# A change to a kernel

A Trainium2 kernel in raw Bass. Each change is traced through the code before it is run; then its result is given, and at the end why.

## The inputs

The reference program's inputs, by name, type and shape:

~~~text
x: float32 [8, 64, 256]
ctx_1024: float32 [8, 1024, 256]
mask_BxSxS2_ik1: int32 [8, 64, 1024]
L0_xattn_w_q: float32 [256, 256]
L0_xattn_w_k: float32 [256, 256]
L0_xattn_w_v: float32 [256, 256]
L0_xattn_w_o: float32 [256, 256]
L0_xattn_b_q: float32 [256]
L0_xattn_b_k: float32 [256]
L0_xattn_b_v: float32 [256]
L0_xattn_b_o: float32 [256]
L0_attn_log_dt: float32 [256, 1]
L0_attn_inv_w_real: float32 [256, 16]
L0_attn_w_imaginary: float32 [256, 16]
L0_attn_B: float32 [256, 16, 2]
L0_attn_P: float32 [1, 256, 16, 2]
L0_attn_C: float32 [256, 16, 2]
L0_attn_D: float32 [256]
L0_ffn_keys: float32 [16, 256]
L0_ffn_w1: float32 [16, 1024, 256]
L0_ffn_b1: float32 [16, 1024]
L0_ffn_w2: float32 [16, 256, 1024]
L0_ffn_b2: float32 [16, 256]
L0_ffn_rw: float32 [16, 256]
L0_ffn_rb: float32 [16]
L1_xattn_gamma: float32 [256]
L1_xattn_beta: float32 [256]
L1_attn_W_in: float32 [1024, 256]
L1_attn_W_out: float32 [256, 512]
L1_attn_W_sB: float32 [16, 512]
L1_attn_W_sC: float32 [16, 512]
L1_attn_W_sD1: float32 [128, 512]
L1_attn_W_sD2: float32 [512, 128]
L1_attn_conv_w: float32 [512, 1, 4]
L1_attn_conv_b: float32 [512]
L1_attn_A_param: float32 [512, 16]
L1_attn_D_param: float32 [512]
L1_ffn_gate_w: float32 [8, 256]
L1_ffn_wg: float32 [8, 128, 256]
L1_ffn_wu: float32 [8, 128, 256]
L1_ffn_wd: float32 [8, 256, 128]
L1_ffn_sg: float32 [128, 256]
L1_ffn_su: float32 [128, 256]
L1_ffn_sd: float32 [256, 128]
~~~

## The kernel

This version passes the check below. Parts that the changes do not touch are left out, as marked.

~~~python
from contextlib import ExitStack
import concourse.bass as bass
import numpy as np
from concourse import mybir
F32 = mybir.dt.float32
F32R = mybir.dt.float32r
I32 = mybir.dt.int32
ACT = mybir.ActivationFunctionType
ALU = mybir.AluOpType
AX = mybir.AxisListType
P = 128
B, S, D = 8, 64, 256
KEYS = 1024
TOK = B * S
TC = TOK // P
DC = D // P
# ... lines 17 to 24 left out
E1, TOP1 = 9, 2
ROUTED1 = E1 - 1
# ... lines 27 to 43 left out
FB = 3
# ... lines 45 to 52 left out
HALVES = (slice(0, TOK // 2), slice(TOK // 2, TOK))
# ... lines 54 to 103 left out
def build(nc, d, out):
    ctx = ExitStack()
    with ctx:
# ... lines 107 to 125 left out
        X = sb("common", "X", [P, TC, D])
        xn = sb("common", "xn", [P, TC, D])
        xnT = sb("common", "xnT", [P, DC, TOK])
# ... lines 129 to 154 left out
        q_part = [sb("phase", f"q_{n}", [P, STACKS, TOK], F32R) for n in ("hi", "lo")]
# ... lines 156 to 211 left out
        w2_lo = [nc.alloc_sbuf_tensor_at(f"w2_lo{k}", [P, EW // 2], F32R, offset=at + EW * 2) for k, at in enumerate(raw_at)]
# ... lines 213 to 224 left out
        conv_act = sb("phase", "conv_act", [P, DC, TOK])
# ... lines 226 to 237 left out
        earlier = sb("common", "earlier", [P, P + 1])
# ... lines 239 to 243 left out
        bc_rows = nc.dram_tensor("bc_rows", (2, NSTATE, TOK), F32, kind="Internal").ap()
# ... lines 245 to 265 left out
        BCbc = sb("phase", "BCbc", [P, 2, NSTATE, TOK])
        Bbc, Cbc = BCbc[:, 0], BCbc[:, 1]
        aT = sb("phase", "aT", [P, CC, TOK])
        gT = sb("phase", "gT", [P, CC, TOK])
        delta = sb("phase", "delta", [P, CC, TOK])
        drive = sb("phase", "drive", [P, CC, TOK])
        gated_sum = sb("phase", "gated_sum", [P, TOK])
        units = {"conv": place["phase"]}
        a_pad = sb("phase", "a_pad", [P, CC, B, S + KER - 1])
        a_last = [a_pad[:].rearrange("p c b s -> p (c b s)")[:, k * TOK:(k + 1) * TOK] for k in range(KER - 1)]
        conv_acc = sb("phase", "conv_acc", [P, CC, TOK])
        units["end"] = place["phase"]
        bc = sb("stage", "bc", [2 * NSTATE, TOK])
        lowT = sb("stage", "lowT", [P, TOK])
        acc = lowT
        inject = [sb("stage", f"inject{k}", [P, GS, TOK]) for k in range(2)]
        shown = [sb("stage", f"shown{k}", [P, GS, TOK]) for k in range(2)]
# ... lines 283 to 290 left out
        wf = [nc.alloc_sbuf_tensor_at(f"wf{n}", [P, FW], F32, offset=raw_at1[n]) for n in range(E1)]
        f_lo = [nc.alloc_sbuf_tensor_at(f"f_lo{n}", [P, FW], F32R, offset=raw_at1[n]) for n in range(E1)]
        f_hi = [nc.alloc_sbuf_tensor_at(f"f_hi{n}", [P, FW], F32R, offset=hi_at1[n]) for n in range(E1)]
        place["phase"] = top + NSTATE * TOK * 4
        x1_hi = sb("phase", "x1_hi", [P, DC, TOK], F32R)
        x1_lo = sb("phase", "x1_lo", [P, DC, TOK], F32R)
        act_f = [sb("phase", f"act_f{k}", [P, TOK]) for k in range(FB)]
        hid_f = [sb("phase", f"hid_f{k}", [P, TOK]) for k in range(FB)]
        hid_hi = [sb("phase", f"hid_hi{k}", [P, TOK], F32R) for k in range(FB)]
        hid_lo = [sb("phase", f"hid_lo{k}", [P, TOK], F32R) for k in range(FB)]
        assert place["phase"] <= top + 2 * NSTATE * TOK * 4
# ... lines 302 to 307 left out
        gate1 = sb("phase", "gate1", [P, TC, E1])
        banks = ctx.enter_context(nc.psum_tensor("banks", [P, 8, 512], F32))
        def pb(i):
            return banks[:, i, :] if isinstance(i, int) else banks[:, bass.ds(i, 1), :].rearrange("p a n -> p (a n)")
# ... lines 312 to 331 left out
        out_done, x_updated = sem("out_done"), sem("x_updated")
# ... lines 333 to 371 left out
        c_landed = raw_loaded[2:2 + SPLIT_ROWS]
        first_tap, exp_soft, projected = (sem(n) for n in ("first_tap", "exp_soft", "projected"))
        out1_done = sem("out1_done")
        logits1_done, centred1, gate1_exp, gate1_ready = (sem(n) for n in ("logits1_done", "centred1", "gate1_exp", "gate1_ready"))
        f_hi_ready, f_lo_ready, x1_hi_ready, x1_lo_ready, gu_done, gu_free, silu1_ready, hid_ready = (
            sem(n) for n in ("f_hi_ready", "f_lo_ready", "x1_hi_ready", "x1_lo_ready", "gu_done", "gu_free", "silu1_ready", "hid_ready"))
        hid_hi_ready, hid_lo_ready, down1_done, combined1 = (
            sem(n) for n in ("hid_hi_ready", "hid_lo_ready", "down1_done", "combined1"))
        def a_held(h, m):
            at = (m % 2) * TOK // 2 if h == 0 else 0
            return pb(A_BANKS[h][m])[:, at:at + TOK // 2]
        def silus(h, m):
            return CC * h + (A_SECOND if h else A_FIRST).index(m) + 1
        def lagged(y, a, k):
            y, a = (of.rearrange("p (b s) -> p b s", b=HALF_B) for of in (y, a))
            return y[:, :, KER - 1 - k:], a[:, :, 0:S - (KER - 1 - k)]
        def starts(m):
            return delta[:, m, :].rearrange("p (b s) -> p b s", b=B)[:, :, 0:1]
        def plain(i):
            return i < PLAIN or i >= COLD
        def up_bank(n):
            late = n - COLD * UNITS
            return pb(UP_BANKS[n % len(UP_BANKS)] if late < 0 else LAST_UP_BANKS[late % len(LAST_UP_BANKS)])
        def raw_loads(k):
            return 16 * len(range(k, TILES, WB))
        def y_stores(k):
            return 16 * len(range(k, COLD, YB))
        def norm_of(k, t):
            return TC * (k - 1) + t + 1
        def piece_at(b, step, last=False):
            return 8 * b + (3 + step - sum(last and step > at for at in NEXT_KEYS_AT))
# ... lines 403 to 409 stand in the diff
            sp.dma_start(X[:], d["x"].rearrange("(c p) n -> p c n", p=P)).then_inc(loaded["x"], 16)
            sp.dma_start(table[:], d["table"]).then_inc(loaded["table"], 16)
            sp.dma_start(first[:], d["first"]).then_inc(loaded["first"], 16)
            sp.dma_start(ctx_raw[:], d["ctxT"][0]).then_inc(ctx_loaded, 16)
            sp.dma_start(rows[:], d["rows"]).then_inc(loaded["rows"], 16)
            sp.dma_start(later[:], d["later"]).then_inc(loaded["later"], 16)
            sp.dma_start(b2[:], d["b2"]).then_inc(loaded["b2"], 16)
            with sp.Fori(0, B - 1) as n:
                sp.wait_ge(ctx_lo_ready, DC * n + DC)
                sp.dma_start(ctx_raw[:], d["ctxT"][bass.ds(n + 1, 1)].rearrange("a p c n -> p (a c) n")).then_inc(ctx_loaded, 16)
            def expert(i):
                if i < E0:
                    of = d["w0"][i]
                else:
                    if i == E0:
                        sp.wait_ge(slots_ready, 2)
                    e = sp.value_load(owner[0:1, i - E0:i - E0 + 1], min_val=0, max_val=E0 - 1)
                    of = d["w0"][bass.ds(e, 1)].rearrange("a p n -> p (a n)")
                sp.dma_start(raw[i % WB][:], of).then_inc(raw_loaded[i % WB], 16)
            def context_T(p):
                sp.dma_start(ctxT2[p][:], d["ctxT"][2 * p:2 * p + 2].rearrange("b p c n -> p b c n"))\
                    .then_inc(ctxT2_loaded[p], 16)
            def context_N(p):
                sp.dma_start(ctxN2[p][:], d["ctxN"][2 * p:2 * p + 2].rearrange("b p k n -> p b k n"))\
                    .then_inc(ctxN2_loaded[p], 16)
            for k, pieces in enumerate((piece_at(B - 2, VALUES_AT[-1]), 8 * B)):
                sp.wait_ge(proj_done, pieces)
                expert(k + 1)
            sp.wait_ge(x_updated, 1)
            sp.wait_ge(pads_ready, 1)
            sp.dma_start(x_slots.rearrange("(p a) n -> p (a n)", p=P).rearrange("p (k n) -> p k n", k=8), over(zero[:], 8, 1))\
# ... lines 441 to 445 left out
            sp.wait_ge(x_updated, 2)
            def masks(of):
                for m in of:
# ... lines 449 to 474 left out
            sp.wait_ge(x_updated, 3)
            context_T(3)
            context_N(3)
            sp.wait_ge(x_updated, 4)
# ... lines 479 to 485 left out
            for k, landed in enumerate((rows_landed, c_landed)):
# ... lines 487 to 491 left out
            for n in range(EARLY_F, E1):
                expert1(n)
            for h in range(2):
                sp.wait_ge(x_updated, LAYERS + h)
                sp.dma_start(out.rearrange("(c p) n -> p c n", p=P)[:, 2 * h:2 * h + 2, :], X[:, 2 * h:2 * h + 2, :]).then_inc(stored, 16)
            sp.wait_ge(stored, 32)
        @block.gpsimd
        def _(pool):
# ... lines 500 to 520 left out
            def context_low(b, k, parts=range(DC)):
                for c in parts:
                    pool.wait_ge(ctx_hi_ready, DC * b + (c + 1))
                    nc.gpsimd.tensor_tensor(ctx_lo[k][:, c, :], ctx_raw[:, c, :], ctx_hi[k][:, c, :].bitcast(F32), ALU.subtract)\
                        .then_inc(ctx_lo_ready, 1)
            def filter_taps():
                N, MN = DC * NSTATE, [P, MODES, DC * NSTATE]
                mul, add, sub = ALU.mult, ALU.add, ALU.subtract
# ... lines 529 to 647 left out
                nc.gpsimd.tensor_tensor(taps[:, 0, :], taps[:, 0, :], part(later, LATER, "D"), add).then_inc(taps_ready, 1)
# ... lines 649 to 654 left out
            for j, n in enumerate(("wk", "wv")):
                pool.wait_ge(w_hi_ready, j + 1)
                nc.gpsimd.tensor_tensor(w_kv[j][1][:], part(first, FIRST, n).rearrange("p (c n) -> p c n", c=DC),
                                        w_kv[j][0][:].bitcast(F32), ALU.subtract).then_inc(w_lo_ready, 1)
# ... lines 659 to 682 left out
            pool.wait_ge(x_updated, 1)
# ... lines 684 to 699 left out
            def down_low(i):
                for h in range(2):
                    pool.wait_ge(w2_hi_ready, w2_before + 2 * i + h + 1)
                    cols = slice(h * EW // 4, (h + 1) * EW // 4)
                    nc.gpsimd.tensor_tensor(w2_lo[i % WB][:, cols], raw[i % WB][:, EW // 2:][:, cols], w2_hi[i % 2][:, cols].bitcast(F32),
                                            ALU.subtract).then_inc(w2_lo_ready, 1)
# ... lines 706 to 742 left out
            for h, cols in enumerate(HALVES):
# ... lines 744 to 775 left out
            def split_low1(n):
                pool.wait_ge(f_hi_ready, n + 1)
                nc.gpsimd.tensor_tensor(f_lo[n][:], wf[n][:], f_hi[n][:].bitcast(F32), ALU.subtract).then_inc(f_lo_ready, 1)
# ... lines 779 to 783 left out
            for n in range(EARLY_HI, E1):
                split_low1(n)
        @block.scalar
        def _(act):
            def transposed(k):
                act.wait_ge(xt_done, 2 * k - 1)
                nc.scalar.activation(xnT[:, 0, :], pb(0), ACT.Copy).then_inc(xt0_ready, 1)
            def token_high(k, in_banks, to, ready, low_ready):
                for c in range(DC):
                    act.wait_ge(xt_done, 2 * k - 5 + c)
                    nc.scalar.activation(to[:, c, :], pb(in_banks[c]), ACT.Copy).then_inc(ready, 1)
                act.wait_ge(low_ready, 1)
                nc.scalar.activation(xnT[:, 0, :], pb(in_banks[0]), ACT.Copy).then_inc(xt0_ready, 1)
            def context_high(b, k):
                act.wait_ge(ctx_loaded, 16 * b + 16)
                for c in range(DC):
                    nc.scalar.activation(ctx_hi[k][:, c, :], ctx_raw[:, c, :], ACT.Copy).then_inc(ctx_hi_ready, 1)
            def key_piece(piece, c, half, bank=4):
                act.wait_ge(proj_done, piece)
                for g in range(2):
                    at = slice(64 * g, 64 * g + 64)
                    nc.scalar.activation(k_stack[at, DC * c + g, half * 512:(half + 1) * 512], pb(bank)[at, :], ACT.Identity,
                                         bias=part(first, FIRST, "bk")[at, c:c + 1]).then_inc(k_hi_ready, 1)
            def batch(b, par, last):
                for i in range(8):
# ... lines 809 to 819 left out
                    elif not (isinstance(b, int) and b == 0):
# ... lines 821 to 823 left out
            def second_half(b, i):
                c, j = divmod(i, PAIRS)
                act.wait_ge(t_done, 16 * b + 2 * i + 2)
                nc.scalar.activation(probsT[c][:, KC // 2:KC, j, :], pb(6).rearrange("p (k n) -> p k n", n=P),
                                     ACT.Copy).then_inc(pt1_ready, 1)
            act.wait_ge(loaded["first"], 16)
            for j, n in enumerate(("wk", "wv")):
                nc.scalar.activation(w_kv[j][0][:], part(first, FIRST, n).rearrange("p (c n) -> p c n", c=DC), ACT.Copy)\
# ... lines 832 to 838 left out
            for half in range(2):
                key_piece(half + 1, 0, half, FIRST_BANKS[half])
# ... lines 841 to 850 left out
            for c in range(DC):
                nc.scalar.activation(xnT[:, c, 0:FRONT], pb(c)[:, 0:FRONT], ACT.Copy).then_inc(front_ready, 1)
            for c in range(DC):
                act.wait_ge(conv_ready, c + 1)
                nc.scalar.activation(conv_act[:, c, 0:FRONT], pb(FRONT_BANKS[c])[:, 0:FRONT], ACT.Silu).then_inc(silu_ready, 1)
            act.wait_ge(xt_done, 3)
            nc.scalar.activation(xnT[:, 0, FRONT:], pb(0)[:, FRONT:], ACT.Copy).then_inc(xt0_ready, 1)
            act.wait_ge(conv_ready, DC + 1)
            nc.scalar.activation(conv_act[:, :, FRONT:], pb(REST_BANK)[:, 0:DC * P].rearrange("p (c n) -> p c n", c=DC), ACT.Silu)\
                .then_inc(silu_ready, 1)
            def take_tokens(p, first, banks):
                act.wait_ge(early_turned, first + p + 1)
                nc.scalar.activation(xnT[:, :, p * P:(p + 1) * P], pb(banks[p])[:, 0:DC * P].rearrange("p (c n) -> p c n", c=DC),
                                     ACT.Copy).then_inc(early_ready, 1)
# ... lines 865 to 871 left out
            def down_high(i, h):
# ... lines 873 to 876 left out
                cols = slice(h * EW // 4, (h + 1) * EW // 4)
                nc.scalar.activation(w2_hi[i % 2][:, cols], raw[i % WB][:, EW // 2:][:, cols], ACT.Copy).then_inc(w2_hi_ready, 1)
            def take_spread(k):
                act.wait_ge(spread_turned, share_before + k + 1)
                nc.scalar.activation(spreadT[k][:], pb(SUM_BANKS[0]).rearrange("p (t n) -> p t n", t=TC), ACT.Copy).then_inc(spreadT_ready, 1)
            def take_gates():
                act.wait_ge(gate_turned, 1)
                nc.scalar.activation(gateT[:], pb(SUM_BANKS[0])[0:E0, :].rearrange("e (t n) -> e t n", t=TC), ACT.Copy).then_inc(gateT_ready, 1)
            def take_last(i):
                act.wait_ge(down_done, UNITS * (i + 1))
                act.wait_ge(y_stored[i % YB], 16 * (i // YB))
                nc.scalar.activation(y_tile[i % YB][:], pb(DOWN_BANKS[i % 2])[:, 0:D], ACT.Copy).then_inc(last_taken, 1)
# ... lines 889 to 921 left out
            def turned_half(p, half, ready):
                act.wait_ge(turned2, 2 * p + 1 + half)
                if p >= 2:
                    act.wait_ge(mixed_done, p - 1)
                nc.scalar.activation(probsT2[p % 2][:, half * KC // 2:(half + 1) * KC // 2, :], pb(4 + half).rearrange("p (k n) -> p k n", n=P),
                                     ACT.Copy).then_inc(ready, 1)
# ... lines 928 to 935 left out
            def take_turned(cols, k):
                act.wait_ge(early_turned, 2 * TC + k + 1)
                for c in range(DC):
                    nc.scalar.activation(xnT[:, c, cols], pb(c)[:, cols], ACT.Copy).then_inc(early_ready, 1)
            def tap_first(h, m):
                act.wait_ge(ag_done, CC + m + 1 if h else (m | 1) + 1)
                nc.scalar.activation(conv_acc[:, m, HALVES[h]], a_held(h, m), ACT.Identity, scale=conv_w[:, m, KER - 1:KER],
                                     bias=part(later, LATER, "conv_b")[:, m:m + 1]).then_inc(first_tap, 1)
                if m == CC - 1:
                    for k in range(KER - 1):
                        last = nc.scalar.activation(a_last[k][:, HALVES[h]], a_held(h, m), ACT.Copy, scale=conv_w[:, m, k:k + 1])
                    last.then_inc(a_ready, 1)
            def silu_a(h, m):
# ... lines 949 to 952 left out
                nc.scalar.activation(aT[:, m, HALVES[h]], conv_acc[:, m, HALVES[h]], ACT.Silu).then_inc(a_silu, 1)
            conv_w = part(later, LATER, "conv_w").rearrange("p (c k) -> p c k", c=CC)
            take_turned(HALVES[0], 0)
            tap_first(0, 0)
            tap_first(0, 1)
            take_turned(slice(TOK - 2 * P, TOK - P), 1)
# ... lines 959 to 961 left out
            nc.scalar.activation(xnT[:, 0, TOK - P:TOK], pb(0)[:, TOK - P:TOK], ACT.Copy).then_inc(xt0_ready, 1)
# ... lines 963 to 973 left out
            nc.scalar.activation(lowT[:], pb(LOW_BANK), ACT.Copy).then_inc(low_ready, 1)
            act.wait_ge(bc_done, 1)
            nc.scalar.activation(bc[:], pb(BC_BANK)[0:2 * NSTATE, :], ACT.Copy).then_inc(bc_ready, 1)
# ... lines 977 to 991 left out
            def decays(m, g):
# ... lines 993 to 996 left out
                    act.wait_ge(shown_ready, n - 1)
                elif n == 1:
                    act.wait_ge(relu_ready, CC)
                for s in range(GS):
                    at = NSTATE * m + GS * g + s
                    last = nc.scalar.activation(two(HELD_BANKS[g % 2])[:, s * TOK:(s + 1) * TOK], delta[:, m, :], ACT.Copy,
                                                scale=exp_a[:, at:at + 1])
                last.then_inc(decay_ready, 1)
            def silu_g(m):
                act.wait_ge(gates_done, m + 1)
                nc.scalar.activation(gT[:, m, :], pb(GATE_BANK), ACT.Silu).then_inc(g_ready, 1)
            def split_high1(n):
                s, earlier_count = wf_loaded[n]
                act.wait_ge(s, earlier_count + 16)
                nc.scalar.activation(f_hi[n][:], wf[n][:], ACT.Copy).then_inc(f_hi_ready, 1)
            act.wait_ge(expa_ready, 1)
            for g in range(GROUPS):
                decays(0, g)
                if g == 1:
                    for m in range(1, CC):
                        exp_of_step(m)
                if g == 2:
                    for m in range(1, CC):
                        log_of_step(m)
            silu_g(0)
            for m in range(1, CC):
                for g in range(GROUPS):
                    decays(m, g)
                    if GROUPS * m + g in SPLIT1_AT:
                        split_high1(SPLIT1_AT[GROUPS * m + g])
                    if g == 4:
# ... lines 1028 to 1034 stand in the diff
                    act.wait_ge(hid_ready, n - FB + 1)
                nc.scalar.activation(act_f[k][:], pb(2 * k), ACT.Silu).then_inc(silu1_ready, 1)
                act.wait_ge(hid_ready, n + 1)
                if n >= FB:
                    act.wait_ge(down1_done, n - FB + 1)
                nc.scalar.activation(hid_hi[k][:], hid_f[k][:], ACT.Copy).then_inc(hid_hi_ready, 1)
                if n == 0:
                    act.wait_ge(centred1, 1)
# ... lines 1043 to 1048 stand in the diff
            def norm_stats(k, t):
                nc.vector.bn_stats(stats[:, t, :], X[:, t, :]).then_inc(stats_ready, 1)
            def norm_moments(k, t):
                dve.wait_ge(stats_ready, norm_of(k, t))
                nc.vector.bn_aggr(moments[:, t, :], stats[:, t, :]).then_inc(moments_ready, 1)
            def norm_variance(k, t):
                dve.wait_ge(moments_ready, norm_of(k, t))
                nc.vector.tensor_scalar_add(vareps[:, t:t + 1], moments[:, t, 1:2], EPS).then_inc(var_ready, 1)
            def norm_tile(k, t):
                dve.wait_ge(rstd_ready, norm_of(k, t))
                nc.vector.tensor_scalar(xn[:, t, :], X[:, t, :], moments[:, t, 0:1], rstd[:, t:t + 1],
                                        ALU.subtract, ALU.mult).then_inc(xn_ready, 1)
            def layer_norm(k):
                for i in range(TC + 3):
                    for stage, do in enumerate((norm_stats, norm_moments, norm_variance, norm_tile)):
                        if 0 <= i - stage < TC:
                            do(k, i - stage)
            def norm_begin(k, t):
                norm_stats(k, t)
                norm_moments(k, t)
                norm_variance(k, t)
            def transposed(k):
                dve.wait_ge(xt_done, 2 * k)
                nc.vector.tensor_copy(xnT[:, 1, :], pb(1)).then_inc(xt1_ready, 1)
            def token_low(k, in_banks, high, high_ready, to, ready):
                for c in range(DC):
                    dve.wait_ge(high_ready, c + 1)
                    nc.vector.tensor_tensor(to[:, c, :], pb(in_banks[c]), high[:, c, :].bitcast(F32), ALU.subtract).then_inc(ready, 1)
                nc.vector.tensor_copy(xnT[:, 1, :], pb(in_banks[1])).then_inc(xt1_ready, 1)
            dve.wait_ge(loaded["x"], 16)
            layer_norm(1)
            transposed(1)
            dve.wait_ge(ctx_hi_ready, DC)
            nc.vector.tensor_tensor(ctx_lo[0][:, 1, :], ctx_raw[:, 1, :], ctx_hi[0][:, 1, :].bitcast(F32), ALU.subtract).then_inc(ctx_lo_ready, 1)
            bq, bk, bv = part(first, FIRST, "bq"), part(first, FIRST, "bk"), part(rows, ROWS, "bv")
            dve.wait_ge(loaded["first"], 16)
            for g in range(STACKS):
                dve.wait_ge(q_hi_ready, g + 1)
                nc.vector.scalar_tensor_tensor(q_part[1][:, g, :], pb(Q_BANKS[g]), bq[:, g:g + 1], q_part[0][:, g, :].bitcast(F32),
                                               ALU.add, ALU.subtract).then_inc(q_lo_ready, 1)
            def key_piece(k_piece, c, half, bank=4):
                cols = slice(half * 512, (half + 1) * 512)
                for g in range(2):
                    at, to = slice(64 * g, 64 * g + 64), slice(64 - 64 * g, 128 - 64 * g)
                    dve.wait_ge(k_hi_ready, 2 * k_piece + (g - 1))
                    last = nc.vector.scalar_tensor_tensor(
                        k_stack[to, DC * c + g, cols], pb(bank)[at, :], bk[at, c:c + 1],
                        k_stack[at, DC * c + g, cols].bitcast(F32), ALU.add, ALU.subtract)
# ... lines 1097 to 1113 left out
            def gather(b, par, c):
# ... lines 1115 to 1122 left out
                nc.vector.tensor_reduce(attn[:, c, par * S:(par + 1) * S], own[:].rearrange("p h s -> p s h"),
                                        AX.X, ALU.add).then_inc(attn_ready, 1)
            def add_tile(n):
                dve.wait_ge(out_done, n + 1)
                dve.wait_ge(tile_added, n + 1)
                to = X[:, n, :] if isinstance(n, int) else X[:, bass.ds(n, 1), :].rearrange("p t n -> p (t n)")
                nc.vector.tensor_tensor(to, to, pb(7)[:, 256:512], ALU.add).then_inc(tile_added, 1)
            def batch(b, par, last, tile=None):
                later_one = not (isinstance(b, int) and b == 0)
                for i in range(8):
                    dve.wait_ge(scores_done, 8 * b + (i + 1))
                    nc.vector.tensor_reduce(negmax_raw[i % 2][:], two(i % 2),
                                            AX.X, ALU.max, negate=True).then_inc(raw_max, 1)
# ... lines 1136 to 1140 left out
                    elif i in VALUES_AT:
                        value_piece(piece_at(b, i, last), b, VALUES_AT.index(i))
                    elif i in NEXT_KEYS_AT and not last:
                        key_piece(4 * b + 5 + NEXT_KEYS_AT.index(i), 0, NEXT_KEYS_AT.index(i))
                    if i == 5 and tile is not None:
# ... lines 1146 to 1156 left out
                    elif later_one:
# ... lines 1158 to 1163 left out
            for half in range(2):
                key_piece(half + 1, 0, half, FIRST_BANKS[half])
            dve.wait_ge(loaded["rows"], 16)
            dve.wait_ge(xn_ready, norm_of(1, TC - 1))
            nc.vector.tensor_tensor(X[:], X[:], over(part(rows, ROWS, "bo"), TC, 1), ALU.add).then_inc(tile_added, 1)
# ... lines 1169 to 1181 left out
            dve.sem_inc(x_updated, 1)
            dve.wait_ge(x_updated, 1)
# ... lines 1184 to 1199 left out
            def add_back(k):
                dve.wait_ge(back_done, k + 1)
                a, b = ((0, 2), (2, 3), (3, 4))[k]
                order.step(nc.vector.tensor_tensor(X[:, a:b, :], X[:, a:b, :], pb(BACK_BANKS[k])[:, 0:(b - a) * D].rearrange("p (t n) -> p t n", n=D),
# ... lines 1204 to 1213 left out
            dve.sem_inc(x_updated, 1)
            norm_begin(3, 3)
            norm_tile(3, 3)
            def top(values, n, before, count, greater, equal, place_of):
# ... lines 1218 to 1228 left out
                order.step(nc.vector.tensor_reduce(place_of, greater, AX.X, ALU.add))
# ... lines 1230 to 1232 left out
            def router():
                dve.wait_ge(logits_done, 1)
                order.step(nc.vector.tensor_tensor(rb[:], pb(SQUARE_BANK)[:, 0:E0], part(rows, ROWS, "rb"), ALU.add))
                for t in range(TC):
                    dve.wait_ge(logits_done, t + 2)
                    dve.wait_ge(ssq_ready, t + 1)
                    order.step(nc.vector.scalar_tensor_tensor(logits[:, t, :], pb(LOGIT_BANKS[t])[:, 0:E0], sumsq[:, t:t + 1], rb[:],
                                                              ALU.subtract, ALU.add))
# ... lines 1241 to 1245 left out
                order.mark(nc.vector.tensor_reduce(more[:], above[:], AX.X, ALU.add))
# ... lines 1247 to 1254 left out
            def centre():
                nc.vector.tensor_tensor(logits[:], logits[:], over(largest[:, :, 0], E0, 2), ALU.subtract).then_inc(centred, 1)
# ... lines 1257 to 1263 left out
            def place_rows():
# ... lines 1265 to 1271 left out
                order.step(nc.vector.tensor_reduce(extra[:], past[:], AX.X, ALU.add))
                order.step(nc.vector.tensor_tensor_scan(extra_sum[:], unit[:, 0:E0], extra[:], 0.0, ALU.mult, ALU.add))
                order.step(nc.vector.tensor_tensor(shift[:], extra_sum[:], extra[:], ALU.subtract))
# ... lines 1275 to 1278 left out
                order.step(nc.vector.tensor_reduce(slot_f[:], gate_of[:], AX.X, ALU.add))
                nc.vector.tensor_copy(slots[:], slot_f[:].rearrange("p t j -> p (t j)")).then_inc(slots_ready, 1)
            def owners():
                order.step(nc.vector.tensor_tensor(ended[:], over(extra_sum[0:1, :], OVER, 1), over(inc[0:1, 0:OVER], E0, 2), ALU.is_lt))
                order.step(nc.vector.tensor_reduce(owner_f[:], ended[:], AX.X, ALU.add))
                nc.vector.tensor_scalar(owner[:], owner_f[:], float(E0 - 1), None, ALU.min).then_inc(slots_ready, 1)
            def gates():
                dve.wait_ge(gate_exp, 1)
                order.step(nc.vector.tensor_tensor(gate[:], gate[:], sel[:], ALU.mult))
                order.step(nc.vector.tensor_reduce(best[:], gate[:], AX.X, ALU.add))
# ... lines 1289 to 1292 left out
                order.step(nc.vector.tensor_reduce(gate_top[:], gate_of[:], AX.X, ALU.add))
            def spread_gates():
# ... lines 1295 to 1300 left out
                order.mark(nc.vector.tensor_reduce(row_of[:], rel[:], AX.X, ALU.add))
                order.step(nc.vector.tensor_tensor(inside[:], inside[:], over(gate_top[:], LAST, 1), ALU.mult))
                nc.vector.tensor_reduce(share[:], inside[:], AX.X, ALU.add).then_inc(share_ready, 1)
# ... lines 1304 to 1315 left out
            def take_mid(n):
# ... lines 1317 to 1321 left out
                nc.vector.tensor_tensor(mid_lo[n % HB][:], held, mid_hi[n % HB][:].bitcast(F32), ALU.subtract).then_inc(mid_lo_ready, 1)
# ... lines 1323 to 1353 left out
            def combine(t):
                dve.wait_ge(gathered[t], 16 * TOP0)
                for j in range(TOP0):
                    order.step(nc.vector.scalar_tensor_tensor(X[:, t, :], y_rows[:, TOP0 * t + j, :], gate_top[:, t, j:j + 1],
                                                              X[:, t, :], ALU.mult, ALU.add))
            def greatest(p):
                k = p % 2
                dve.wait_ge(scores2_done, p + 1)
                order.step(nc.vector.tensor_reduce(stat2[:, p, 0:1], two(k), AX.X, ALU.max))
                nc.vector.tensor_scalar(stat2[:, p, 0:1], stat2[:, p, 0:1], -1.0 / 16, None, ALU.mult).then_inc(max2_ready, 1)
            def normalise(p):
# ... lines 1365 to 1371 left out
                nc.vector.scalar_tensor_tensor(scaled, raw, moments[:, p, 0:1], part(rows, ROWS, "gamma"),
                                               ALU.subtract, ALU.mult).then_inc(mixed_taken, 1)
                dve.wait_ge(mixed_taken, p + 1)
                dve.wait_ge(pair_rstd_ready, p + 1)
                order.mark(nc.vector.scalar_tensor_tensor(X[:, p, :], scaled, stat2[:, p, 3:4], X[:, p, :], ALU.mult, ALU.add))
            def add_sums(a, b):
                dve.wait_ge(bias_done, (b + 1) // 2)
                order.step(nc.vector.tensor_tensor(X[:, a:b, :], X[:, a:b, :],
                                                   banks[:, 2:4, :].rearrange("p a (t n) -> p (a t) n", n=D)[:, a:b, :], ALU.add))
            def arrive(t):
# ... lines 1382 to 1384 left out
                order.mark(nc.vector.tensor_tensor(X[:, t, :], X[:, t, :], part(rows, ROWS, "beta"), ALU.add))
            def leave(p):
                order.settle()
                if p == TC - 1:
                    dve.sem_inc(x_updated, 1)
# ... lines 1390 to 1400 left out
            dve.sem_inc(x_updated, 1)
# ... lines 1402 to 1410 left out
            nc.vector.tensor_copy(xnT[:, 1, TOK - P:TOK], pb(1)[:, TOK - P:TOK]).then_inc(xt1_ready, 1)
            conv_w = part(later, LATER, "conv_w").rearrange("p (c k) -> p c k", c=CC)
            def tap(h, m, k):
                y, a = lagged(conv_acc[:, m, HALVES[h]], a_held(h, m), k)
# ... lines 1415 to 1485 left out
            for h in range(2):
                dve.wait_ge(out1_done, h + 1)
                last = nc.vector.tensor_copy(X[:, 2 * h:2 * h + 2, :], pb(6 + h).rearrange("p (t n) -> p t n", t=2))
            last.then_inc(x_updated, 1)
            dve.wait_ge(x_updated, 5)
            layer_norm(6)
            token_low(6, X1_BANKS, x1_hi, x1_hi_ready, x1_lo, x1_lo_ready)
            def centre_logits():
                dve.wait_ge(logits1_done, 1)
                raw_logits = pb(6)[:, 0:TC * ROUTED1].rearrange("p (t e) -> p t e", t=TC)
                order.step(nc.vector.tensor_reduce(best1[:], raw_logits, AX.X, ALU.max))
                nc.vector.tensor_tensor(logits1[:], raw_logits, over(best1[:], ROUTED1, 2), ALU.subtract).then_inc(centred1, 1)
                nc.vector.memset(gate1[:], 1.0).then_inc(gate1_ready, 1)
            def route():
                dve.wait_ge(gate1_exp, 1)
                order.step(nc.vector.tensor_reduce(best1[:], logits1[:], AX.X, ALU.add))
                order.step(nc.vector.reciprocal(best1[:], best1[:]))
                order.step(nc.vector.tensor_tensor(logits1[:], logits1[:], over(best1[:], ROUTED1, 2), ALU.mult))
                yield from top(logits1[:], ROUTED1, "before1", TOP1, above1[:], tied1[:], rank1[:])
                dve.wait_ge(gate1_ready, 1)
                nc.vector.tensor_tensor(gate1[:, :, 0:ROUTED1], logits1[:], rank1[:], ALU.mult).then_inc(gate1_ready, 1)
                dve.wait_ge(gate1_ready, 2)
            def hidden1(n):
                k = n % FB
                dve.wait_ge(silu1_ready, n + 1)
                if n >= FB:
                    dve.wait_ge(hid_hi_ready, n - FB + 1)
                nc.vector.tensor_tensor(hid_f[k][:], act_f[k][:], pb(2 * k + 1), ALU.mult).then_inc(hid_ready, 1)
            def hidden1_low(n):
                k = n % FB
                dve.wait_ge(hid_ready, n + 1)
                dve.wait_ge(hid_hi_ready, n + 1)
# ... lines 1518 to 1534 stand in the diff
            dve.wait_ge(centred1, 1)
            hidden1(1)
# ... lines 1537 to 1548 stand in the diff
                return nc.tensor.matmul(o, lhsT, rhs, start=start, stop=stop)
            def weights(tile, layout, name, parts):
                return part(tile, layout, name).rearrange("p (c n) -> p c n", c=parts)
            def keep_running(bank, times, columns=later[:, 0:512]):
                for _ in range(times):
                    mm(pb(bank), ident, columns, True, True)
            def transpose_tokens(k, tiles=range(TC), early=None, in_banks=(0, 1)):
                for t in tiles:
                    pe.wait_ge(xn_ready, norm_of(k, t))
                    for c in range(DC):
                        done = nc.tensor.transpose(pb(in_banks[c])[:, t * P:(t + 1) * P], xn[:, t, c * P:(c + 1) * P], ident)
                        if early and t == tiles[-1] and c == DC - 1:
                            done.then_inc(early, 1)
                        if t == TC - 1:
                            done.then_inc(xt_done, 1)
            pe.wait_ge(loaded["table"], 16)
            keep_running(4, 1, table[:, 0:512])
            transpose_tokens(1)
            keep_running(4, 1, table[:, 0:512])
            pe.wait_ge(loaded["first"], 16)
            wq = weights(first, FIRST, "wq", DC)
            pe.wait_ge(xt0_ready, 1)
            pe.wait_ge(xt1_ready, 1)
            for g in range(STACKS):
                for i in range(DC):
                    last = mm(pb(Q_BANKS[g]), wq[:, i, g * P:(g + 1) * P], xnT[:, i, :], i == 0, i == DC - 1)
                last.then_inc(q_done, 1)
            def three(o, a, b):
                passes = [(a[x][i], b[y][i]) for i in range(DC) for x, y in ((0, 0), (0, 1), (1, 0))]
                for n, (x, y) in enumerate(passes):
                    last = mm(o, x, y, n == 0, n == len(passes) - 1)
                return last
            def project_keys(piece, b, par, c, half, bank=4):
# ... lines 1582 to 1585 left out
                ctx = [[of[par][:, i, half * 512:(half + 1) * 512] for i in range(DC)] for of in (ctx_hi, ctx_lo)]
                three(pb(bank), w, ctx).then_inc(proj_done, 1)
            def project_values(piece, b, par, v):
                pe.wait_ge(piece_taken, piece - 1)
                w = [[w_kv[1][x][:, i, :] for i in range(DC)] for x in range(2)]
                for kc in (2 * v, 2 * v + 1):
                    ctx = [[of[par][:, i, kc * P:(kc + 1) * P] for i in range(DC)] for of in (ctx_hi, ctx_lo)]
                    last = three(pb(4)[:, (kc % 2) * D:(kc % 2 + 1) * D], ctx, w)
                last.then_inc(proj_done, 1)
            def turn(b, i):
                pe.wait_ge(exp_done, 8 * b + (i + 1))
                for half in range(2):
                    if not (isinstance(b, int) and b == 0 and i == 0):
                        pe.wait_ge(pt1_ready if half else pt0_ready, 8 * b + i)
                    for k in range(KC // 2):
                        kc = half * (KC // 2) + k
                        last = nc.tensor.transpose(pb(5 + half)[:, k * P:(k + 1) * P],
# ... lines 1603 to 1626 left out
            def project_piece(b, par, i, last):
# ... lines 1628 to 1630 left out
                elif i in VALUES_AT:
                    project_values(piece, b, par, VALUES_AT.index(i))
                elif not last:
                    project_keys(piece, b + 1, 1 - par, 0, NEXT_KEYS_AT.index(i))
            def batch(b, par, last, tile=None):
                later_one = not (isinstance(b, int) and b == 0)
                for i in range(8):
# ... lines 1638 to 1647 left out
                    for half in range(2):
                        for n, q in enumerate(q_stack):
                            done = mm(pb(2 * (i % 2) + half), q[:, g, 2 * (i % 2):2 * (i % 2) + 2, :],
                                      k_stack[:, g, half * 512:(half + 1) * 512], n == 0, n == 1)
# ... lines 1652 to 1654 left out
                    if i == 5 and tile is not None:
                        project_out(tile)
                    elif i == 0 and later_one:
                        weigh(b - 1, 0, 3)
                    elif 1 <= i < 5 and later_one:
                        weigh(b - 1, 1, i - 1)
                    elif i >= 5:
# ... lines 1662 to 1664 left out
                    elif later_one:
                        turn(b - 1, 7)
                    if i == 5 and tile is not None:
# ... lines 1668 to 1670 left out
            for half in range(2):
                project_keys(half + 1, 0, 0, 0, half, FIRST_BANKS[half])
# ... lines 1673 to 1687 left out
            def conv_into_rest(c, l, source, begin=False, end=False):
                a, b = max(source[0], FRONT - l * S), min(source[1], TOK - l * S)
# ... lines 1690 to 1694 left out
            def turn_back(tiles, bank):
                for n, t in enumerate(tiles):
# ... lines 1697 to 1712 left out
            for c in range(DC):
                conv_into_rest(c, 1, (FRONT, TOK))
                last = conv_into_rest(c, 0, (FRONT, TOK), end=c == DC - 1)
# ... lines 1716 to 1752 left out
            def down(n):
# ... lines 1754 to 1769 left out
                else:
                    cols = slice(u * D, (u + 1) * D)
# ... lines 1772 to 1774 left out
                for k, (h, w) in enumerate(passes):
# ... lines 1776 to 1846 left out
            def open_scores(p):
# ... lines 1848 to 1851 left out
                for half in range(2):
                    mm(pb(2 * k + half), ident_r[:], mask_add[p][:, half * 512:(half + 1) * 512], True, False)
            def score2(p):
# ... lines 1855 to 1857 left out
                for half in range(2):
                    for c in range(DC):
                        for b in range(2):
                            last = mm(pb(2 * k + half)[64 * b:64 * b + 64, :], xnT[:, c, p * P + S * b:p * P + S * (b + 1)],
                                      ctxT2[p][:, b, c, half * 512:(half + 1) * 512], False, c == DC - 1)
                last.then_inc(scores2_done, 1)
            def turn2(p):
                pe.wait_ge(exp2_done, p + 1)
                for half in range(2):
                    if p:
                        pe.wait_ge(right2_ready if half else left2_ready, p)
                    for j in range(KC // 2):
                        kc = half * (KC // 2) + j
                        last = nc.tensor.transpose(pb(4 + half)[:, j * P:(j + 1) * P], probs2[p % 2][:, kc * P:(kc + 1) * P], ident)
# ... lines 1872 to 1901 left out
            def project_in(o, m, cols=slice(0, TOK)):
# ... lines 1903 to 1906 left out
            for m in range(CC):
                project_in(a_held(0, m), m, HALVES[0]).then_inc(ag_done, 1)
# ... lines 1909 to 1915 left out
            for m in range(CC):
                project_in(a_held(1, m), m, HALVES[1]).then_inc(ag_done, 1)
            w_sd1, w_sbc = weights(later, LATER, "w_sd1", CC), weights(later, LATER, "w_sbc", CC)
            def project_low(h, m):
                pe.wait_ge(a_silu, silus(h, m))
                return mm(pb(LOW_BANK)[:, HALVES[h]], w_sd1[:, m, :], aT[:, m, HALVES[h]], silus(h, m) == CC * h + 1, silus(h, m) == CC * (h + 1))
            def project_bc(h, m):
                return mm(pb(BC_BANK)[0:2 * NSTATE, HALVES[h]], w_sbc[:, m, :], aT[:, m, HALVES[h]],
# ... lines 1924 to 1947 left out
            def sum_states(m, g):
# ... lines 1949 to 1952 left out
                elif g == 0:
                    pe.wait_ge(gated_ready, 2 * m - 1)
                for s in range(GS):
                    last = mm(pb(Y_BANK), ident, shown[g % 2][:, s, :], g == 0 and s == 0, g == GROUPS - 1 and s == GS - 1)
                last.then_inc(shown_used, 1)
                if g == GROUPS - 1:
                    pe.wait_ge(shown_used, GROUPS * (m + 1))
                    pe.sem_inc(y_ready, 1)
            w_out = weights(later, LATER, "w_out", CC).rearrange("p c n -> p (c n)")
            def project_out1(m, last):
                pe.wait_ge(gated_ready, 2 * m + 2)
                for t in range(TC):
                    done = mm(pb(6 + t // 2)[:, (t % 2) * D:(t % 2 + 1) * D], gated_sum[:, t * P:(t + 1) * P],
                              w_out[:, m * D:(m + 1) * D], False, last and t % 2 == 1)
                    if last and t % 2:
                        done.then_inc(out1_done, 1)
                if not last:
                    done.then_inc(projected, 1)
            pe.wait_ge(bc_ready, 1)
            for t in range(TC):
                last = mm(pb(6 + t // 2)[:, (t % 2) * D:(t % 2 + 1) * D], ident, X[:, t, :], t % 2 == 0, False)
            last.then_inc(projected, 1)
            for m in range(CC):
                for g in range(GROUPS):
                    sum_states(m, g)
                    if g == 1:
                        project_gate(m)
                    if m and g == 3:
                        project_out1(m - 1, False)
            project_out1(CC - 1, True)
# ... lines 1983 to 2010 stand in the diff
            pe.wait_ge(xt1_ready, 4)
            gate_w = weights(later, LATER, "gate_w", DC)
            for t in range(TC):
                for c in range(DC):
                    last = mm(pb(6)[:, t * ROUTED1:(t + 1) * ROUTED1], xnT[:, c, t * P:(t + 1) * P], gate_w[:, c, :],
# ... lines 2016 to 2025 stand in the diff
        a, b = TABLE[name]
        t[:, a:b] = np.asarray(value, np.float64).reshape(P, b - a) if np.ndim(value) > 1 else value
    p = np.arange(P)
    put("ident", np.eye(P))
    pick = p[None, :PAIR_W] // DH == p[:, None] // S
    put("pick", pick)
    put("quad", p[:, None] % 64 // DH == np.arange(4))
    for name, n in (("before0", E0), ("before1", ROUTED1)):
        put(name, (np.arange(n)[None, :] < np.arange(n)[:, None]).ravel())
    omega = np.exp(-2j * np.pi * np.arange(MODES) / B)
    omega[MODES - 1] = -1.0
    put("ar", (2 * (1 - omega)).real)
    put("ai", (2 * (1 - omega)).imag)
    put("cr", (1 + omega).real)
    put("ci", (1 + omega).imag)
    often = np.array([1, 2, 2, 2, 1]) * 2 / B
    turn = 2 * np.pi * np.outer(np.arange(B), np.arange(MODES)) / B
    put("alpha", (often * np.cos(turn)).ravel())
    beta = -often * np.sin(turn)
    beta[:, [0, MODES - 1]] = 0
    put("beta", beta.ravel())
    put("ones", np.ones(P))
    put("minus_half", np.full(TC, -0.5))
    put("minus_one", np.full(DC * MODES, -1.0))
    return t
def _layouts(x, ctx_1024, mask_BxSxS2_ik1, **w):
    g = {k: np.asarray(v) for k, v in w.items()}
    def rows_in(m):
        m = m.reshape(m.shape[0] // P, P, -1)
        return np.ascontiguousarray(m.transpose(1, 0, 2)).reshape(P, -1)
# ... lines 2056 to 2059 left out
    out = {"x": np.asarray(x).reshape(TOK, D)}
# ... lines 2061 to 2063 left out
    out["mask"] = np.asarray(mask_BxSxS2_ik1).reshape(TOK, KEYS)
# ... lines 2065 to 2087 left out
    up = up.transpose(0, 3, 1, 2).reshape(E1, DC, P, 2, P).transpose(0, 2, 3, 1, 4).reshape(E1, P, -1)
# ... lines 2089 to 2091 left out
def kernel(**inputs):
# ... lines 2093 to 2098 left out
    out = nc.dram_tensor("out", (TOK, D), F32, kind="ExternalOutput").ap()
# ... lines 2100 to 2102 left out
~~~

## The check

Each version is built for the chip and then run in the instruction-level simulator with its race detector on. The run must end, and the outputs must be finite and agree with the reference within bounds. A version can fail by a data race, a semaphore race, a deadlock, NaN or inf, wrong values, a read of memory that it has not written, or a refusal by the build. The simulator fills memory that was never written with NaN and refuses most reads of bytes that still belong to an earlier tile.

## Change 1, to the kernel above

~~~diff
--- before.py
+++ after.py
@@ -403,7 +403,7 @@
         wf_loaded = [(s, 16) for s in loaded.values()] + [(ctx_loaded, 16 * B), (mask_loaded, 16 * TC), (raw_loaded[0], raw_loads(0))]
         assert len(wf_loaded) == E1
         def down_bank1(n):
-            return 6 if n < E1 - 1 else 0
+            return {E1 - 3: 0, E1 - 2: 2}.get(n, 6)
         block = ctx.enter_context(nc.Block())
         @block.sync
         def _(sp):
@@ -1028,7 +1028,7 @@
                         silu_g(m)
             act.wait_ge(x_updated, 5)
             token_high(6, X1_BANKS, x1_hi, x1_hi_ready, x1_lo_ready)
-            for n in range(E1):
+            for n in range(E1 - 1):
                 k = n % FB
                 act.wait_ge(gu_done, n + 1)
                 if n >= FB:
@@ -1043,6 +1043,15 @@
                     nc.scalar.activation(logits1[:], logits1[:], ACT.Exp).then_inc(gate1_exp, 1)
                 elif n + EARLY_HI - 1 < E1:
                     split_high1(n + EARLY_HI - 1)
+            k = (E1 - 1) % FB
+            act.wait_ge(hid_ready, E1 - FB)
+            for h, tok in enumerate(HALVES):
+                act.wait_ge(gu_done, E1 + h)
+                nc.scalar.activation(act_f[k][:, tok], pb(2 * k + h)[:, 0:TOK // 2], ACT.Silu).then_inc(silu1_ready, 1)
+                act.wait_ge(hid_ready, E1 + h)
+                if h == 0:
+                    act.wait_ge(down1_done, E1 - FB)
+                nc.scalar.activation(hid_hi[k][:, tok], hid_f[k][:, tok], ACT.Copy).then_inc(hid_hi_ready, 1)
         @block.vector
         def _(dve):
             order = Order(dve, dve_step)
@@ -1518,17 +1527,35 @@
                 if n >= FB:
                     dve.wait_ge(down1_done, n - FB + 1)
                 nc.vector.tensor_tensor(hid_lo[k][:], hid_f[k][:], hid_hi[k][:].bitcast(F32), ALU.subtract).then_inc(hid_lo_ready, 1)
+            def last_hidden(h):
+                k, tok = (E1 - 1) % FB, HALVES[h]
+                dve.wait_ge(silu1_ready, E1 + h)
+                if h == 0:
+                    dve.wait_ge(hid_hi_ready, E1 - FB)
+                nc.vector.tensor_tensor(hid_f[k][:, tok], act_f[k][:, tok], pb(2 * k + h)[:, TOK // 2:TOK], ALU.mult).then_inc(hid_ready, 1)
+            def last_hidden_low(h):
+                k, tok = (E1 - 1) % FB, HALVES[h]
+                dve.wait_ge(hid_ready, E1 + h)
+                dve.wait_ge(hid_hi_ready, E1 + h)
+                if h == 0:
+                    dve.wait_ge(down1_done, E1 - FB)
+                nc.vector.tensor_tensor(hid_lo[k][:, tok], hid_f[k][:, tok], hid_hi[k][:, tok].bitcast(F32), ALU.subtract)\
+                    .then_inc(hid_lo_ready, 1)
+            def add_gated(n, tiles):
+                for t in tiles:
+                    y = pb(down_bank1(n) + t // 2)[:, (t % 2) * D:(t % 2 + 1) * D]
+                    last = nc.vector.scalar_tensor_tensor(X[:, t, :], y, gate1[:, t, n:n + 1], X[:, t, :], ALU.mult, ALU.add)
+                return last
             def combine1(n):
                 dve.wait_ge(down1_done, n + 1)
                 if n:
                     dve.wait_ge(combined1, n)
-                for t in range(TC):
-                    y = pb(down_bank1(n) + t // 2)[:, (t % 2) * D:(t % 2 + 1) * D]
-                    last = nc.vector.scalar_tensor_tensor(X[:, t, :], y, gate1[:, t, n:n + 1], X[:, t, :], ALU.mult, ALU.add)
-                    if n == E1 - 1 and t % 2:
-                        last.then_inc(x_updated, 1)
-                if n < E1 - 1:
-                    last.then_inc(combined1, 1)
+                add_gated(n, range(TC)).then_inc(combined1, 1)
+            def combine_half(n, h):
+                k = n - (E1 - 3)
+                dve.wait_ge(down1_done, (E1 - 2, E1 - 1 + h, E1 + 1 + h)[k])
+                dve.wait_ge(combined1, (E1 - 3, E1 - 2 + h, E1 + h)[k])
+                add_gated(n, (2 * h, 2 * h + 1)).then_inc(*((x_updated, 1) if n == E1 - 1 else (combined1, 1)))
             hidden1(0)
             centre_logits()
             hidden1_low(0)
@@ -1537,12 +1564,20 @@
             for _ in route():
                 pass
             hidden1_low(1)
-            for n in range(E1):
-                if n + 2 < E1:
-                    hidden1(n + 2)
+            for n in range(E1 - 3):
+                hidden1(n + 2)
                 combine1(n)
-                if n + 2 < E1:
-                    hidden1_low(n + 2)
+                hidden1_low(n + 2)
+            combine_half(E1 - 3, 0)
+            last_hidden(0)
+            combine_half(E1 - 3, 1)
+            last_hidden_low(0)
+            combine_half(E1 - 2, 0)
+            last_hidden(1)
+            last_hidden_low(1)
+            combine_half(E1 - 2, 1)
+            for h in range(2):
+                combine_half(E1 - 1, h)
         @block.tensor
         def _(pe):
             def mm(o, lhsT, rhs, start, stop):
@@ -1983,28 +2018,32 @@
             keep_running(GATE_BANK, 3)
             transpose_tokens(6, in_banks=X1_BANKS)
             keep_running(GATE_BANK, 2)
-            def gate_up(n):
+            def gate_up(n, half=None):
                 k = n % FB
+                tok = slice(0, TOK) if half is None else HALVES[half]
                 pe.wait_ge(f_lo_ready, n + 1)
                 if n >= FB:
                     pe.wait_ge(hid_ready, n - FB + 1)
                 for g in range(2):
                     w = [[of[n][:, (g * DC + c) * P:(g * DC + c + 1) * P] for c in range(DC)] for of in (f_hi, f_lo)]
-                    last = three(pb(2 * k + g), w, [[of[:, c, :] for c in range(DC)] for of in (x1_hi, x1_lo)])
+                    o = pb(2 * k + g) if half is None else pb(2 * k + half)[:, HALVES[g]]
+                    last = three(o, w, [[of[:, c, tok] for c in range(DC)] for of in (x1_hi, x1_lo)])
                 last.then_inc(gu_done, 1)
-            def down1(n):
+            def down_tiles(n, tiles):
                 k = n % FB
-                pe.wait_ge(hid_lo_ready, n + 1)
-                if n == 0:
-                    pe.wait_ge(centred1, 1)
-                elif n < E1 - 1:
-                    pe.wait_ge(combined1, n)
-                for t in range(TC):
+                for t in tiles:
                     tok = slice(t * P, (t + 1) * P)
                     hi, lo, w_hi_, w_lo_ = hid_hi[k][:, tok], hid_lo[k][:, tok], f_hi[n][:, 2 * D:3 * D], f_lo[n][:, 2 * D:3 * D]
                     for i, (h, w) in enumerate(((hi, w_hi_), (hi, w_lo_), (lo, w_hi_))):
                         last = mm(pb(down_bank1(n) + t // 2)[:, (t % 2) * D:(t % 2 + 1) * D], h, w, i == 0, i == 2)
                 last.then_inc(down1_done, 1)
+            def down1(n):
+                pe.wait_ge(hid_lo_ready, n + 1)
+                if n == 0:
+                    pe.wait_ge(centred1, 1)
+                elif n < E1 - 3:
+                    pe.wait_ge(combined1, n)
+                down_tiles(n, range(TC))
             pe.wait_ge(x1_lo_ready, DC)
             gate_up(0)
             pe.wait_ge(xt0_ready, 4)
@@ -2016,10 +2055,19 @@
                               c == 0, c == DC - 1)
             last.then_inc(logits1_done, 1)
             gate_up(1)
-            for n in range(E1):
-                if n + 2 < E1:
-                    gate_up(n + 2)
+            for n in range(E1 - 3):
+                gate_up(n + 2)
                 down1(n)
+            down1(E1 - 3)
+            gate_up(E1 - 1, 0)
+            pe.wait_ge(hid_lo_ready, E1 - 1)
+            down_tiles(E1 - 2, (0, 1))
+            gate_up(E1 - 1, 1)
+            down_tiles(E1 - 2, (2, 3))
+            pe.wait_ge(combined1, E1 - 3)
+            for h in range(2):
+                pe.wait_ge(hid_lo_ready, E1 + h)
+                down_tiles(E1 - 1, (2 * h, 2 * h + 1))
 def _tables():
     t = np.zeros((P, TABLE_W), np.float32)
     def put(name, value):
~~~

### Trace

1. Hunks in order.
- `down_bank1`: expert 6 → 0, expert 7 → 2, all others → 6.
- Scalar: the loop shrinks to `range(E1 - 1)`, and the last expert runs in two token halves (`act_f`, `hid_hi`, `silu1_ready`, `hid_hi_ready`).
- Vector: `last_hidden`, `last_hidden_low`, `add_gated` and `combine_half` are new, with a new tail order (`hid_f`, `hid_lo`, `X`, `combined1`, `x_updated`).
- Tensor: `gate_up` takes a half, `down_tiles` is split from `down1`, and there is a new tail (banks 0-7, `gu_done`, `down1_done`).

2. Constants: E1 = 9, FB = 3, TC = 4, TOK = 512, D = 256, and each half is 256 tokens. Experts 5 and 8 share slot k = 2, expert 6 has k = 0, and expert 7 has k = 1. Full `gate_up` uses banks 2k and 2k+1: expert 6 on 0/1, expert 7 on 2/3, expert 5 on 4/5. The halves of expert 8 use `pb(2 * k + half)`: bank 4 for half 0 and bank 5 for half 1, with gate in columns 0:256 and up in 256:512.

3. Final semaphore counts, each semaphore having one producing engine.
- `gu_done`: 8 after experts 0-7, then 9 and 10.
- `silu1_ready`, `hid_ready`, `hid_hi_ready`, `hid_lo_ready`: 8 after experts 0-7, then 9 and 10.
- `down1_done`: 7 after experts 0-6, 8 and 9 for the halves of expert 7, 10 and 11 for those of expert 8.
- `combined1`: 6 after `combine1(0..5)`, 7 and 8 for expert 6, 9 and 10 for expert 7.

The `combine_half` waits on `down1_done` are (7, 8+h, 10+h), each naming its own half. On `combined1` they are (6, 7+h, 9+h), the previous write of that half of X. All match.

4. Does `down1(6)` overwrite something live, given that it has no `combined1` wait? It writes banks 0 and 1. Their last contents are expert 6's gate and up, read by the Silu on `pb(0)` and by `hidden1(6)` on `pb(1)`. `pe.wait_ge(hid_lo_ready, 7)` needs `hidden1_low(6)`, which follows `hid_ready` 7 and `hid_hi_ready` 7; `hidden1(6)` itself waited for `silu1_ready` 7. Both reads are finished.

For expert 7, `pe.wait_ge(hid_lo_ready, E1 - 1)` is 8 and frees banks 2 and 3 by the same chain. For expert 8, banks 6 and 7 were last read by `combine1(5)`, and `pe.wait_ge(combined1, E1 - 3)` is 6. Earlier trips keep theirs: n = 0 waits `centred1`, n = 1 waits combined1 1, and n = 5 waits 5.

5. Can the split `gate_up(8)` collide with readers? It waits `hid_ready` 6, so `hidden1(5)` has left bank 5 and, through its silu wait, the Silu has left bank 4. Half 1 writes bank 5 while half 0 is read from bank 4. In bank 4 the scalar engine reads gate first, and the vector engine reads up only after `silu1_ready` 9, so two engines do not share the bank at once.

The PE has finished both column groups before `gu_done` 9. Does the second group's start damage the first? The Trainium skill's PSUM page says `first_mm` clears bits over the whole bank but not data; the gate group is already complete when the up group starts. The same holds for the two tiles in each down bank.

6. Are down writes and combine reads kept to different banks? `down_tiles(7, (0, 1))` fills bank 2, and `combine_half(7, 0)` reads bank 2 after count 8 while tiles 2 and 3 go to bank 3. Expert 8 does the same with 6 and 7, after counts 10 and 11. Expert 6 is read only after both banks are done, at count 7. No pair meets.

7. Slot reuse in SBUF for k = 2.
- `act_f[2]`: `act.wait_ge(hid_ready, 6)` follows `hidden1(5)`, its last reader.
- `hid_f[2]`: the vector engine waits `hid_hi_ready` 6 before half 0; its own read in `hidden1_low(5)` is complete too, since `hid_lo_ready` for expert 5 fed `down1(5)` and the vector engine waited `down1_done` 6 in `combine1(5)`.
- `hid_hi[2]` and `hid_lo[2]`: `down1_done` 6 means `down1(5)` has read both.

The second halves come later on the same queues, so the waits made at h = 0 still hold. Each half of `hid_hi` follows `hid_ready` 9 or 10, and each half of `hid_lo` follows `hid_hi_ready` 9 or 10. `down_tiles(8, ...)` waits 9 for tokens 0:256 and 10 for 256:512, matching tiles (0,1) and (2,3).

8. Does shortening the scalar loop lose a `split_high1`? The call sits under `n + EARLY_HI - 1 < E1`; EARLY_HI is unseen. At n = 8 it fires only if EARLY_HI is below 2. In the passing code that call would follow `gu_done` 9, which needs `f_lo_ready` 9, hence that very split; it would have deadlocked. So n = 8 split nothing.

9. Is there a circular wait in the tail?
- PE: down1(6) → gate_up(8,0) → down(7,01) → gate_up(8,1) → down(7,23) → down(8,·).
- Vector: combine(6,0) needs count 7; last_hidden(0) needs silu 9, from gate_up(8,0); combine(6,1) needs only 7; last_hidden_low(0) needs hid_hi 9; combine(7,0) needs 8; last_hidden(1) needs silu 10.
- Silu 10 needs gate_up(8,1), which waits on no combine. Before it, `hid_lo_ready` 8 was raised in the n = 5 trip, ahead of every half combine.
- The scalar waits `hid_ready` 9 between its halves; last_hidden(0) supplies that without needing half 1.
- Combine(7,1) needs 9, then down(8,·) needs `combined1` 6 and `hid_lo_ready` 9 and 10, all raised earlier.

Every wait has a producer ahead of it.

10. Output: `combine_half(8, h)` raises `x_updated` once per half, as before, after tiles 2h and 2h+1. The sync engine's `LAYERS + h` wait stores exactly those tiles. X halves are disjoint between h = 0 and h = 1, so the store of half 0 does not meet later adds.

11. Operands: `add_gated` has one PSUM tensor input, and `last_hidden` pairs SBUF `act_f` with PSUM. Matmul outputs are 256 columns inside one bank, and `HALVES[g]` is a valid column slice of 512. The low subtraction uses `.bitcast(F32)` on `hid_hi` as the full form does. No new buffer is allocated.

12. The riskiest access is the `down1(6)` write to banks 0 and 1 without a combine wait; `hid_lo_ready` 7 closes it. Reuse of banks 6 and 7 by expert 8 is closed by `combined1` 6. Counts, halves and order agree on every traced trip, so the forecast is a pass, with small doubt left for unprinted lines.

Verdict before the run: it passes the check (chance of passing: 90 in 100).

### Result

The version passed the check. It also gave the right result on a Trainium2 chip.

## Why change 1 passed

A near version failed with a data race:

~~~text
PsumBankConflict: PSUM bank conflict (core 0): Activation READ(banks) and the earlier PE WRITE(banks) both use PSUM bank 4, partitions 0-31, and nothing orders them: the earlier instruction is PE instruction #3765 and engine Activation is only synchronized with PE instructions through #3753.
Prior Instruction I-10199 :  PE Matmult out=[dt.float32@banks_set+2304:[[4096, 128], [1, 256]]] in=[dt.float32r@x1_hi_260_set+768:[[1024, 128], [1, 256]], dt.float32r@f_lo8_250_set+128:[[768, 128], [1, 128]]] start_tensor_calc=False stop_tensor_calc=True tile_size=(128, 128) tile_position=(0, 0) 
[cut]
~~~

From that version to this one (the hunks that bear on the fault; one other is left out):

~~~diff
--- before.py
+++ after.py
@@ -1048,5 +1048,5 @@
             for h, tok in enumerate(HALVES):
                 act.wait_ge(gu_done, E1 + h)
-                nc.scalar.activation(act_f[k][:, tok], pb(2 * k)[:, tok], ACT.Silu).then_inc(silu1_ready, 1)
+                nc.scalar.activation(act_f[k][:, tok], pb(2 * k + h)[:, 0:TOK // 2], ACT.Silu).then_inc(silu1_ready, 1)
                 act.wait_ge(hid_ready, E1 + h)
                 if h == 0:
@@ -1533,5 +1533,5 @@
                 if h == 0:
                     dve.wait_ge(hid_hi_ready, E1 - FB)
-                nc.vector.tensor_tensor(hid_f[k][:, tok], act_f[k][:, tok], pb(2 * k + 1)[:, tok], ALU.mult).then_inc(hid_ready, 1)
+                nc.vector.tensor_tensor(hid_f[k][:, tok], act_f[k][:, tok], pb(2 * k + h)[:, TOK // 2:TOK], ALU.mult).then_inc(hid_ready, 1)
             def last_hidden_low(h):
                 k, tok = (E1 - 1) % FB, HALVES[h]
@@ -2019,6 +2019,7 @@
             transpose_tokens(6, in_banks=X1_BANKS)
             keep_running(GATE_BANK, 2)
-            def gate_up(n, tok=slice(0, TOK)):
+            def gate_up(n, half=None):
                 k = n % FB
+                tok = slice(0, TOK) if half is None else HALVES[half]
                 pe.wait_ge(f_lo_ready, n + 1)
                 if n >= FB:
@@ -2026,5 +2027,6 @@
                 for g in range(2):
                     w = [[of[n][:, (g * DC + c) * P:(g * DC + c + 1) * P] for c in range(DC)] for of in (f_hi, f_lo)]
-                    last = three(pb(2 * k + g)[:, tok], w, [[of[:, c, tok] for c in range(DC)] for of in (x1_hi, x1_lo)])
+                    o = pb(2 * k + g) if half is None else pb(2 * k + half)[:, HALVES[g]]
+                    last = three(o, w, [[of[:, c, tok] for c in range(DC)] for of in (x1_hi, x1_lo)])
                 last.then_inc(gu_done, 1)
             def down_tiles(n, tiles):
@@ -2058,8 +2060,8 @@
                 down1(n)
             down1(E1 - 3)
-            gate_up(E1 - 1, HALVES[0])
+            gate_up(E1 - 1, 0)
             pe.wait_ge(hid_lo_ready, E1 - 1)
             down_tiles(E1 - 2, (0, 1))
-            gate_up(E1 - 1, HALVES[1])
+            gate_up(E1 - 1, 1)
             down_tiles(E1 - 2, (2, 3))
             pe.wait_ge(combined1, E1 - 3)
~~~

The place most open to breaking is the split of expert 8's gate/up product. `gate_up(E1 - 1, 1)` runs without waiting for half 0's readers: its only slot wait, `hid_ready` 6, concerns expert 5. What keeps it right is `pb(2 * k + half)[:, HALVES[g]]`, with the matching reads `pb(2 * k + h)`. Half 0 lies wholly in bank 4 and half 1 in bank 5.

The near version used `pb(2 * k + g)[:, tok]`, so both halves of the gate shared bank 4. Its message shows that write: `banks` offset 2304 = 4 × 512 + 256, which is bank 4, columns 256:512. `x1_hi` +768 is c = 1 with tokens from 256, and `f_lo8` +128 is the gate weight for c = 1.

Activation was ordered only through PE #3753. Twelve instructions later comes #3765, which fits 6 matmuls of `down_tiles(E1 - 2, (0, 1))` plus 6 of half 1's gate. The read is therefore likely half 0's Silu of columns 0:256.

The deciding rule comes from the message and agrees with the Trainium skill's PSUM page: two engines may not use one bank and quadrant unordered, disjoint columns included. The changed version passed in the simulator and, separately, gave the right result on a chip. The near version on a chip: not run.

The trace in hindsight. Step 5 decided it: "Half 1 writes bank 5 while half 0 is read from bank 4" is exactly what separates the two versions at the conflict that the message names. No step that bears on the verdict is false; only step 3's "each naming its own half" is loose, since the `down1_done` wait of 7 names the whole of expert 6, as step 6 says. Step 3's counts recompute: `combined1` waits of 6, 7+h and 9+h each name the previous write of that half of X. Step 8 rested on the unprinted `EARLY_HI`, but its argument holds for either case, since a split at n = 8 would wait on `gu_done` 9, which needs that split. Step 10 rested on the unprinted value of `LAYERS`. The pass settles the doubt over unprinted lines as far as the simulator goes, and the chip result was right too.

To carry over. When a PSUM product is split by tokens so that one half is read while the other is computed, check that each half has its own bank, since disjoint columns of one bank still conflict when nothing orders the two engines.
